# A change to a kernel

A Trainium2 kernel in raw Bass. Each change is traced through the code before it is run; then its result is given, and at the end why.

## The inputs

From the reference program:

~~~python
kernel_name = 'mk_gnn_preln_d1_gnn_r8_c4ee98'
_drawn_inputs = setup_inputs
def setup_inputs(seed: int=0):
    np.random.seed(seed)
    _w = jnp.asarray
    def _rec_inputs():
        import jax
        import jax.numpy as jnp
        _gk = jax.random.key(seed)
        x = -0.000202 + 1 * jax.random.normal(jax.random.fold_in(_gk, 1), (6250, 128), jnp.float32)
        src = jax.random.randint(jax.random.fold_in(_gk, 2), (200000,), 0, 6250, jnp.int32)
        dst = jnp.minimum((6250 * jax.random.uniform(jax.random.fold_in(_gk, 3), (200000,)) ** 2.0).astype(jnp.int32), 49999)
        _o = jnp.argsort(dst, stable=True)
        src = src[_o]
        dst = dst[_o]
        edge_attr_4 = -0.000107899 + 1.00008 * jax.random.normal(jax.random.fold_in(_gk, 11), (200000, 4), jnp.float32)
        edge_attr_8 = jax.random.uniform(jax.random.fold_in(_gk, 12), (200000, 8), jnp.float32, 0.0, 1)
        return (x, src, dst, edge_attr_4, edge_attr_8)
    x, src, dst, edge_attr_4, edge_attr_8 = _rec_inputs()
    def _L0_gnn_setup():
        import jax, jax.numpy as jnp
        import numpy as np
        MUL = 32
        N_NODES = 6250
        N_EDGES = 100000
        R3 = np.sqrt(3.0).astype(np.float32)
        key = jax.random.key(seed)
        ks = jax.random.split(key, 12)
        inp = {}
        inp['node_feats'] = jax.random.normal(ks[0], (N_NODES, 4 * MUL), dtype=jnp.float32)
        inp['edge_attrs'] = jax.random.normal(ks[1], (N_EDGES, 4), dtype=jnp.float32)
        inp['edge_feats'] = jax.random.uniform(ks[2], (N_EDGES, 8), dtype=jnp.float32)
        inp['edge_index'] = jax.random.randint(ks[3], (2, N_EDGES), 0, N_NODES)
        inp['W_up_s'] = jax.random.normal(ks[4], (MUL, MUL), dtype=jnp.float32)
        inp['W_up_v'] = jax.random.normal(ks[5], (MUL, MUL), dtype=jnp.float32)
        inp['A1'] = jax.random.normal(ks[6], (8, 64), dtype=jnp.float32) / np.sqrt(8.0)
        inp['b1'] = jnp.zeros((64,), dtype=jnp.float32)
        inp['A2'] = jax.random.normal(ks[7], (64, 64), dtype=jnp.float32) / np.sqrt(64.0)
        inp['b2'] = jnp.zeros((64,), dtype=jnp.float32)
        inp['A3'] = jax.random.normal(ks[8], (64, 4 * MUL), dtype=jnp.float32) * (10.0 * np.sqrt(6.0 / (64 + 4 * MUL)))
        inp['W_out_s'] = jax.random.normal(ks[9], (2 * MUL, MUL), dtype=jnp.float32)
        inp['W_out_v'] = jax.random.normal(ks[10], (2 * MUL, MUL), dtype=jnp.float32)
        return inp
    _L0_gnn_all = _L0_gnn_setup()
    _L0_gnn_in = {k: v for k, v in _L0_gnn_all.items() if k in ('W_up_s', 'W_up_v', 'A1', 'b1', 'A2', 'b2', 'A3', 'W_out_s', 'W_out_v')}
    del _L0_gnn_all
    return {'x': x, 'src': src, 'dst': dst, 'edge_attr_4': edge_attr_4, 'edge_attr_8': edge_attr_8, 'L0_gnn_W_up_s': _L0_gnn_in['W_up_s'], 'L0_gnn_W_up_v': _L0_gnn_in['W_up_v'], 'L0_gnn_A1': _L0_gnn_in['A1'], 'L0_gnn_b1': _L0_gnn_in['b1'], 'L0_gnn_A2': _L0_gnn_in['A2'], 'L0_gnn_b2': _L0_gnn_in['b2'], 'L0_gnn_A3': _L0_gnn_in['A3'], 'L0_gnn_W_out_s': _L0_gnn_in['W_out_s'], 'L0_gnn_W_out_v': _L0_gnn_in['W_out_v']}
def setup_inputs(seed=0):
    import zlib
    import numpy as np
    out = dict(_drawn_inputs(seed))
    spreads = {'L0_gnn_b1': (0.0, 0.1), 'L0_gnn_b2': (0.0, 0.1)}
    factors = {}
    for name, (base, spread) in spreads.items():
        noise = np.random.default_rng([zlib.crc32(name.encode()), seed]).standard_normal(out[name].shape)
        drawn = base * np.exp(spread * noise) if base else spread * noise
        out[name] = jnp.asarray(drawn.astype(out[name].dtype))
    for name, factor in factors.items():
        out[name] = (out[name] * factor).astype(out[name].dtype)
    return out
~~~

## The kernel

This version passes the check below. Parts that the changes do not touch are left out, as marked.

~~~python
from contextlib import ExitStack
import numpy as np
import concourse.bass as bass
from concourse import mybir
F32, I32 = mybir.dt.float32, mybir.dt.int32
ALU, ACT, AX = mybir.AluOpType, mybir.ActivationFunctionType, mybir.AxisListType
P = 128
MUL = 32
F = 4 * MUL
HID = 64
EF = 8
N_NODES, N_EDGES = 6250, 200000
NT = -(-N_NODES // P)
NPAD = NT * P
CT = 7
NCH = NT // CT
PIECES = [(0, 4), (4, 3)]
GROUP = 2 * P
QT = 4
QUADS = 4
OW = QT
TILES = QT * QUADS
BLOCK = TILES * P
BODY = 2
QB = BODY * QUADS
NJ = -(-N_EDGES // (BLOCK * BODY))
NB = NJ * BODY
NW = NB * BLOCK // GROUP
HT = TILES // 2
EPAD = NB * BLOCK
W = 32
GP = 112
XW = NPAD + W
MAX_ROUNDS = NPAD // W + 1
PICK_SLOT = QT * QB - 1
PICK_STEPS = 6
PICK_BLOCKS = [NT * c // PICK_STEPS for c in range(PICK_STEPS + 1)]
SLOTS = 2
MSG_SLOTS = 4
HOT_SLOTS = 4
OCTS = QB // 2
CH = 2 * F
WINDOW_LAG = 2 * OW
EPS = 1e-5
MLP_HALF = HT * P // 2
MLP_WEIGHT_LOADS = 2 * 5
OUT_WEIGHT_LOADS = 2 + 3 * 2
OCT_EDGES = 2 * QT * P
LAST_EDGES = N_EDGES - (NJ - 1) * BODY * BLOCK
MSG_CREDIT = QB
SCATTER_CREDIT = MSG_SLOTS
W_CREDIT = QB
SUMS_CREDIT = 2
TURN_CREDIT = 2
OUT_CREDIT = 2
ADD_CREDIT = 2 * OW
SRC_CREDIT = 16
PICKED_CREDIT = 1
HALF_CREDIT = 2
def quad_tiles(p):
    o, half = divmod(p, 2)
    begins = [o * OCT_EDGES + w * GROUP + half * P for w in range(OW)]
    return sum(b < LAST_EDGES for b in begins)
def quad_gathers(p):
    return QT - 1 if QT * (p + 1) - 1 == PICK_SLOT else QT
def gnn_layer_kernel(nc, x, xT, src, dst, dst_groups, picks, attr, efT, Wus, Wuv, A1, b1, A2, b2, A3, Wos, Wov, outT):
    table = nc.dram_tensor("node_table", (NPAD, F), F32, kind="Internal").ap()
    starts_dram = nc.dram_tensor("window_starts", (1, NW), F32, kind="Internal").ap()
    spans_dram = nc.dram_tensor("window_spans", (1, NW), F32, kind="Internal").ap()
    ctx = ExitStack()
    with ctx:
        def sb(name, shape, dt=F32):
            return ctx.enter_context(nc.sbuf_tensor(name, shape, dt))
        def pb(name, shape):
            return ctx.enter_context(nc.psum_tensor(name, shape, F32))
        def sem(name):
            return ctx.enter_context(nc.semaphore(name))
# ... lines 78 to 82 left out
        a3_bd = sb("a3_bd", [2 * HID, 2 * F])
        b1_sb = sb("b1_sb", [2 * HID, 1])
        b2_sb = sb("b2_sb", [2 * HID, 1])
# ... lines 86 to 106 left out
        scaled_eps = sb("scaled_eps", [P, 1])
        std = sb("std", [P, NT])
        rstd = sb("rstd", [P, NT])
        rows = sb("rows", [P, QT * QB, F])
        msgs = sb("msgs", [P, MSG_SLOTS, QT, 2, F])
        onehot = sb("onehot", [P, HOT_SLOTS, HT, 4, W])
        rel = sb("rel", [P, HT])
        sums = sb("sums", [P, 2, CH + F])
        sums_t = sb("sums_t", [P, 2, 2, P])
        h1 = sb("h1", [2 * HID, 2, MLP_HALF])
        h2 = sb("h2", [2 * HID, BODY, 2, MLP_HALF])
        ef_in = sb("ef_in", [2 * EF, BODY, 2 * MLP_HALF])
        attr_in = sb("attr_in", [P, BODY, TILES * 4])
        dst_in = sb("dst_in", [P, BODY, TILES], I32)
        picks_in = sb("picks_in", [P, P], I32)
        node_i = sb("node_i", [P, NT], I32)
        src_in = sb("src_in", [P, BODY, TILES], I32)
        x_sb = sb("x_sb", [P, NT, F])
# ... lines 125 to 129 left out
        ps2 = pb("ps2", [P, 1, 512])
# ... lines 131 to 159 left out
        table_stored = sem("table_stored")
# ... lines 161 to 166 left out
        round_step = sem("round_step")
        ef_loaded = [sem(f"ef_loaded{b}") for b in range(BODY)]
        attr_loaded = [sem(f"attr_loaded{b}") for b in range(BODY)]
        src_loaded = [sem(f"src_loaded{b}") for b in range(BODY)]
        gathered = [sem(f"gathered{p}") for p in range(QB)]
        src_again = sem("src_again")
        picks_loaded = sem("picks_loaded")
        pick_ready = sem("pick_ready")
        pick_used = sem("pick_used")
        picked = sem("picked")
        slots_claimed = sem("slots_claimed")
        l1_done = sem("l1_done")
        h1_ready = sem("h1_ready")
        l2_done = sem("l2_done")
        h2_ready = sem("h2_ready")
        w_ready = sem("w_ready")
        msgs_ready = sem("msgs_ready")
        rel_ready = sem("rel_ready")
        eq_ready = sem("eq_ready")
        onehot_ready = sem("onehot_ready")
        scatter_done = sem("scatter_done")
        sums_copied = sem("sums_copied")
        sums_turned = sem("sums_turned")
        turned_copied = sem("turned_copied")
        out_ready = sem("out_ready")
        window_added = sem("window_added")
        out_stored = sem("out_stored")
        round_sems = [round_step, *ef_loaded, *attr_loaded, *src_loaded, *gathered, src_again, picks_loaded, pick_ready, pick_used, picked, slots_claimed, l1_done, h1_ready, l2_done,
                      h2_ready, w_ready, msgs_ready, rel_ready, eq_ready, onehot_ready, scatter_done, sums_copied, sums_turned, turned_copied, out_ready,
                      window_added]
        with nc.Block() as block:
# ... lines 198 to 412 left out
        with nc.Fori(0, rounds):
            with nc.Block() as block:
                @block.sync
                def _(sp):
                    def load_ef(j, b):
                        sp.dma_start(ef_in[:, b, :], efT[bass.ds(j * BODY + b, 1), :, :].rearrange("a p n -> (a p) n")
                                     ).then_inc(ef_loaded[b], 16)
                    def load_attr(j, b):
                        n = bass.ds(j * BODY + b, 1)
                        sp.dma_start(attr_in[:, b, :], attr[n, :, :].rearrange("a p n -> (a p) n")).then_inc(attr_loaded[b], 16)
                        sp.dma_start(dst_in[:, b, :], dst[n, :, :].rearrange("a p n -> (a p) n")).then_inc(attr_loaded[b], 16)
                    def load_src(j, b):
                        sp.dma_start(src_in[:, b, :], src[bass.ds(j * BODY + b, 1), :, :].rearrange("a p n -> (a p) n")
                                     ).then_inc(src_loaded[b], 16)
                    def load_picks(j):
                        sp.dma_start(picks_in[:, :], picks[bass.ds(j, 1), :].broadcast_to([P, P])).then_inc(picks_loaded, 16)
                    load_picks(0)
                    for b in range(BODY):
                        sp.sem_inc(src_loaded[b], SRC_CREDIT)
                    for b in range(BODY):
                        load_ef(0, b)
                        load_attr(0, b)
                    sp.wait_ge(pick_ready, PICK_STEPS)
                    load_picks(1)
                    with sp.Fori(0, NJ - 1) as j:
                        for b in range(BODY):
                            last_quad = b * QUADS + QUADS - 1
                            sp.wait_ge(gathered[last_quad], j * 16 * quad_gathers(last_quad) + 16 * quad_gathers(last_quad))
                            load_src(j + 1, b)
                            sp.wait_ge(l1_done, j * 2 * BODY + 2 * b + 2)
                            load_ef(j + 1, b)
                            sp.wait_ge(onehot_ready, j * 2 * BODY + 2 * b + 2)
                            load_attr(j + 1, b)
                        sp.wait_ge(pick_ready, j * PICK_STEPS + 2 * PICK_STEPS)
                        load_picks(j + 2)
                    for p in range(QB):
                        sp.wait_ge(gathered[p], (NJ - 1) * 16 * quad_gathers(p) + 16 * quad_tiles(p))
                    for b in range(BODY):
# ... lines 451 to 453 left out
                def _(pool):
                    pool.wait_ge(table_stored, 16 * NCH * len(PIECES))
                    def gather(j, p, tiles=QT):
# ... lines 457 to 461 left out
                        for t in range(tiles):
                            at = QT * k + t
                            pool.indirect_dma_start(
                                out=rows[:, QT * p + t, :], out_offset=None, in_=table,
                                in_offset=bass.IndirectOffsetOnAxis(ap=src_in[:, b, at:at + 1], axis=0),
                            ).then_inc(gathered[p], 16)
                    with pool.Fori(0, NJ - 1) as j:
                        for p in range(QB):
                            gather(j, p, quad_gathers(p))
                    for p in range(QB):
                        gather(NJ - 1, p, quad_tiles(p))
                    for p in range(QB):
                        pool.wait_ge(gathered[p], (NJ - 1) * 16 * quad_gathers(p) + 16 * quad_tiles(p))
                    pool.dma_reset()
                @block.scalar
                def _(act):
# ... lines 478 to 481 left out
                    def silu_1(j, o):
                        m = j * OCTS + o
                        act.wait_ge(l1_done, m + 1)
                        act.wait_ge(l2_done, m + 1)
                        act.activation(h1[:, o % 2, :], ps1[:, 0, :], ACT.Silu, bias=b1_sb[:, 0:1]).then_inc(h1_ready, 1)
                    def silu_2(j, o):
                        m = j * OCTS + o
                        b, h = divmod(o, 2)
                        act.wait_ge(l2_done, m + 1 + HALF_CREDIT)
                        act.wait_ge(w_ready, j * QB + 2 * o + 2)
                        act.activation(h2[:, b, h, :], ps2[:, 0, :], ACT.Silu, bias=b2_sb[:, 0:1]).then_inc(h2_ready, 1)
                    def copy_sums(j, o, picks=True):
                        act.wait_ge(scatter_done, j * QB + 2 * o + 2 + SCATTER_CREDIT)
                        act.wait_ge(sums_turned, j * OCTS + o + 1)
                        cols = CH + F if picks and o < PICK_STEPS // 2 else CH
                        if cols > CH:
                            act.wait_ge(picked, j * 2 + (1 if o == 2 else 0) + PICKED_CREDIT)
                        act.activation(sums[:, o % 2, 0:cols], pss[:, o % 2, 0:cols], ACT.Copy).then_inc(sums_copied, 1)
                    def copy_turned(j, o):
                        act.wait_ge(sums_turned, j * OCTS + o + 1 + TURN_CREDIT)
                        act.wait_ge(out_ready, j * OCTS + o + 1)
                        act.activation(sums_t[:, o % 2], pst.rearrange("p (k n) -> p k n", k=2),
                                       ACT.Copy).then_inc(turned_copied, 1)
                    def iteration(j, first=False, last=False):
                        for o in range(OCTS):
                            ahead = (j, o + 2) if o + 2 < OCTS else (j + 1, o + 2 - OCTS)
                            before = not (first and o == 0)
                            if before:
                                copy_sums(j, o - 1, not last)
                            if not (last and o + 2 >= OCTS):
                                silu_1(*ahead)
                            if before:
                                copy_turned(j, o - 1)
                            if not (last and o + 2 >= OCTS):
                                silu_2(*ahead)
                    for o in range(2):
                        silu_1(0, o)
# ... lines 519 to 521 left out
                    with act.Fori(1, NJ - 1) as j:
                        iteration(j)
                    iteration(NJ - 1, last=True)
                    copy_sums(NJ - 1, OCTS - 1, False)
                    copy_turned(NJ - 1, OCTS - 1)
                @block.vector
                def _(dve):
                    dve.sem_inc(msgs_ready, MSG_CREDIT)
# ... lines 530 to 544 left out
                            start_now[:, bass.ds(j * 2 * QB + g * OW, OW)].unsqueeze(1).broadcast_to([P, 2, OW]),
                            ALU.subtract).then_inc(rel_ready, 1)
                    def equal(j, g):
                        dve.wait_ge(rel_ready, j * 4 + g + 1)
                        dve.tensor_tensor(eq, iota_ps.unsqueeze(1).broadcast_to([P, HT, W]),
                                          rel[:, :].unsqueeze(2).broadcast_to([P, HT, W]),
                                          ALU.is_equal).then_inc(eq_ready, 1)
                    def scale(j, g):
                        b, h = divmod(g, 2)
                        dve.wait_ge(eq_ready, j * 4 + g + 1)
                        dve.tensor_tensor(
                            onehot[:, g, :, :, :],
                            eq.unsqueeze(2).broadcast_to([P, HT, 4, W]),
                            attr_in[:, b, h * 4 * HT:(h + 1) * 4 * HT].rearrange("p (t c) -> p t c", c=4)
                            .unsqueeze(3).broadcast_to([P, HT, 4, W]),
                            ALU.mult).then_inc(onehot_ready, 1)
                    def pick_blocks(j, c):
                        if c == 0:
                            dve.wait_ge(picks_loaded, j * 16 + 16)
                        n = slice(PICK_BLOCKS[c], PICK_BLOCKS[c + 1])
                        nt = PICK_BLOCKS[c + 1] - PICK_BLOCKS[c]
                        dve.tensor_tensor(pick[:, n, :], picks_in[:, :].unsqueeze(1).broadcast_to([P, nt, P]),
                                          node_ps[:, n].unsqueeze(2).broadcast_to([P, nt, P]),
                                          ALU.is_equal).then_inc(pick_ready, 1)
                    def place_picked(j, n):
                        dve.wait_ge(sums_copied, j * OCTS + 2 + n + SUMS_CREDIT)
                        dve.wait_ge(picked, j * 2 + n + PICKED_CREDIT)
                        so_far = rows[:, PICK_SLOT, :] if n else sums[:, 1, CH:CH + F]
                        dve.tensor_tensor(rows[:, PICK_SLOT, :], so_far, sums[:, 0, CH:CH + F],
                                          ALU.add).then_inc(picked, 1)
                        if n:
                            dve.wait_ge(picked, j * 2 + 2 + PICKED_CREDIT)
                    def messages(j, p, tiles):
                        dve.wait_ge(gathered[p], j * 16 * quad_gathers(p) + 16 * tiles)
                        dve.wait_ge(w_ready, j * QB + p + 1 + W_CREDIT)
                        dve.wait_ge(scatter_done, j * QB + p + 1)
                        g = rows[:, QT * p:QT * (p + 1), :].rearrange("p t (c u) -> p t c u", c=4)
                        m = msgs[:, p % MSG_SLOTS].rearrange("p t k (c u) -> p t k c u", c=4)
                        w = psw[:, p % SLOTS]
                        dve.tensor_tensor(m[:, :, :, 0, :], g[:, :, 0, :].unsqueeze(2).broadcast_to([P, QT, 2, MUL]),
# ... lines 585 to 589 left out
                    def add_window(j, n):
                        o, i = divmod(n, OW)
                        (start,) = nc.values_load_multi_w_load_instructions(
                            start_at[0:1, bass.ds(j * 2 * QB + n, 1)], engines=[mybir.EngineType.DVE],
                            min_val=0, max_val=NPAD,
                            skip_runtime_bounds_check_because="the round's first steps clamp the starts")[1]
                        if i == 0:
                            dve.wait_ge(out_ready, j * OCTS + o + 1 + OUT_CREDIT)
                        dve.wait_ge(window_added, j * 2 * QB + n + ADD_CREDIT)
                        at = xT_sb[:, bass.ds(start, W)]
                        dve.tensor_tensor(at, at, pso[:, i * W:(i + 1) * W], ALU.add).then_inc(window_added, 1)
                    def iteration(j, first=False, last=False):
                        for p in range(QB):
                            g = p // 2 + 1
                            ahead = (j + g // 4, g % 4) if not (last and 2 * g >= QB) else None
                            n = 2 * p - WINDOW_LAG
                            if p % 2 == 0 and not (first and n < 0):
                                for i in range(OW):
                                    add_window(j, n + i)
                            if not last and p in (QB - 3, QB - 1):
                                place_picked(j, (p - QB + 3) // 2)
                            messages(j, p, quad_tiles(p) if last else quad_gathers(p))
                            if not last and 1 <= p <= PICK_STEPS:
                                dve.wait_ge(pick_used, j * PICK_STEPS + p)
                                pick_blocks(j + 1, p - 1)
                            if ahead and p % 2 == 0:
                                relative(*ahead)
                                equal(*ahead)
                            elif ahead:
                                scale(*ahead)
# ... lines 620 to 625 left out
                    with dve.Fori(1, NJ - 1) as j:
                        iteration(j)
                    iteration(NJ - 1, last=True)
                    for n in range(2 * QB - WINDOW_LAG, 2 * QB):
                        add_window(NJ - 1, n)
                @block.tensor
                def _(pe):
# ... lines 633 to 648 left out
                    def layer_3(j, p):
                        o, half = divmod(p, 2)
                        b, h = divmod(o, 2)
                        pe.wait_ge(h2_ready, j * OCTS + o + 1 + HALF_CREDIT)
                        pe.wait_ge(msgs_ready, j * QB + p - 1 + MSG_CREDIT)
                        for i in range(2):
                            last = nc.tensor.matmul(
                                psw[:, p % SLOTS, 2 * i:2 * i + 2].rearrange("p b c d e -> p (b c d e)"),
                                h2[:, b, h, (2 * half + i) * P:(2 * half + i + 1) * P], a3_bd[:, :], start=True, stop=True)
                        last.then_inc(w_ready, 1)
                    def scatter(j, p):
                        o, half = divmod(p, 2)
# ... lines 661 to 664 left out
                        for c in range(4):
                            for w in range(OW):
# ... lines 667 to 670 left out
                                else:
                                    moving = m[:, 1, :].rearrange("p (k u) -> p k u", k=4)[:, 0:c + 1:c, :]
                                    to = acc.rearrange("p (k u) -> p k u", k=8)[:, 3 + c:8:4 - c, :]
                                last = nc.tensor.matmul(to, onehot[:, o, QT * half + w, c, :], moving,
                                                        start=(half == 0 and c == 0), stop=(half == 1 and c == 3),
                                                        skip_group_check=True)
                        last.then_inc(scatter_done, 1)
                    def pick_rows(j, p):
                        pe.wait_ge(pick_ready, j * PICK_STEPS + p + 1)
                        o = p // 2
                        for t in range(PICK_BLOCKS[p], PICK_BLOCKS[p + 1]):
                            last = nc.tensor.matmul(pss[:, o % 2, CH:CH + F], pick[:, t, :], tab_sb[:, t, :],
                                                    start=False, stop=(p % 2 == 1 and t == PICK_BLOCKS[p + 1] - 1),
                                                    skip_group_check=True)
                        last.then_inc(pick_used, 1)
                    def turn(j, o):
                        pe.wait_ge(sums_copied, j * OCTS + o + 1 + SUMS_CREDIT)
                        pe.wait_ge(window_added, j * 2 * QB + OW * o + ADD_CREDIT)
                        pe.wait_ge(turned_copied, j * OCTS + o + TURN_CREDIT)
                        for k in range(2):
                            last = nc.tensor.transpose(pst[:, k * P:(k + 1) * P], sums[:, o % 2, k * P:(k + 1) * P],
                                                       identity[:, :])
                        last.then_inc(sums_turned, 1)
                    def project(j, o):
                        pe.wait_ge(turned_copied, j * OCTS + o + 1 + TURN_CREDIT)
                        for k in range(2):
                            last = nc.tensor.matmul(pso, w_out[:, k, :], sums_t[:, o % 2, k, :],
                                                    start=(k == 0), stop=(k == 1))
                        last.then_inc(out_ready, 1)
                    def iteration(j, first=False, last=False):
                        for p in range(QB):
                            o, half = divmod(p, 2)
                            ahead = (j, o + 2) if o + 2 < OCTS else (j + 1, o + 2 - OCTS)
                            if p + 1 < QB:
                                layer_3(j, p + 1)
                            elif not last:
                                layer_3(j + 1, 0)
                            if half == 1 and not (first and o == 0):
                                project(j, o - 1)
                            if not (last and o + 2 >= OCTS):
                                (layer_1, layer_2)[half](*ahead)
                            if half == 0 and not (first and o == 0):
                                turn(j, o - 1)
                            if half == 0:
                                scatter(j, p)
                            if not last and p < PICK_STEPS:
                                pick_rows(j, p)
                            if half == 1:
                                scatter(j, p)
# ... lines 720 to 725 left out
                    with pe.Fori(1, NJ - 1) as j:
                        iteration(j)
                    iteration(NJ - 1, last=True)
                    turn(NJ - 1, OCTS - 1)
                    project(NJ - 1, OCTS - 1)
            first_sem, last_sem = round_sems[0].num, round_sems[-1].num
            assert last_sem - first_sem == len(round_sems) - 1
            nc.all_engine_barrier(sems_to_clear=range(first_sem, last_sem + 1))
        with nc.Block() as block:
            @block.sync
            def _(sp):
                sp.dma_start(outT, xT_sb[:, 0:NPAD]).then_inc(out_stored, 16)
                sp.wait_ge(out_stored, 16)
FEATURES = np.concatenate([np.arange(MUL)] + [MUL + 3 * np.arange(MUL) + i for i in range(3)])
WEIGHT_COLUMNS = np.concatenate([MUL * k + np.arange(MUL) for k in (0, 2, 1, 3)])
def kernel(x, src, dst, edge_attr_4, edge_attr_8, L0_gnn_W_up_s, L0_gnn_W_up_v, L0_gnn_A1, L0_gnn_b1, L0_gnn_A2,
# ... lines 742 to 744 left out
    x, src, dst = np.asarray(x), np.asarray(src), np.asarray(dst)
    attr, ef = np.asarray(edge_attr_4), np.asarray(edge_attr_8)
    pad = EPAD - N_EDGES
    x_pad = np.pad(x, ((0, NPAD - N_NODES), (0, 0)))
    dst_pad = np.pad(dst, (0, pad), mode="edge")
    octs = lambda a: a.reshape(NB, OCTS // BODY, OW, 2, P, -1).transpose(0, 1, 3, 2, 4, 5)
    tiles = lambda a: np.ascontiguousarray(octs(a).reshape(NB, TILES, P, -1).transpose(0, 2, 1, 3).reshape(NB, P, -1))
    senders = tiles(np.pad(src, (0, pad)))
    picks = senders.reshape(NJ, BODY, P, TILES)[:, PICK_SLOT // TILES, :, PICK_SLOT % TILES]
    arrays = {
        "x": x_pad,
        "xT": np.ascontiguousarray(x_pad[:, FEATURES].T),
        "src": senders,
        "picks": np.pad(picks, ((0, 1), (0, 0))),
        "dst": tiles(dst_pad),
        "dst_groups": dst_pad.reshape(GP, NW // GP, GROUP),
        "attr": tiles(np.pad(attr, ((0, pad), (0, 0)))),
        "efT": np.ascontiguousarray(octs(np.pad(ef, ((0, pad), (0, 0)))).reshape(NB, TILES // 2, 2, P, EF)
                                    .transpose(0, 2, 4, 1, 3).reshape(NB, 2 * EF, BLOCK // 2)),
        "Wus": np.asarray(L0_gnn_W_up_s),
        "Wuv": np.asarray(L0_gnn_W_up_v),
        "A1": np.asarray(L0_gnn_A1),
# ... lines 767 to 774 left out
    args = {n: nc.dram_tensor(f"in_{n}", a.shape, mybir.dt.from_np(a.dtype), kind="ExternalInput").ap()
            for n, a in arrays.items()}
    outT = nc.dram_tensor("out_T", (F, NPAD), F32, kind="ExternalOutput").ap()
# ... lines 778 to 784 left out
~~~

## The check

Each version is built for the chip and then run in the instruction-level simulator with its race detector on. The run must end, and the outputs must be finite and agree with the reference within bounds. A version can fail by a data race, a semaphore race, a deadlock, NaN or inf, wrong values, a read of memory that it has not written, or a refusal by the build. The simulator fills memory that was never written with NaN and refuses most reads of bytes that still belong to an earlier tile.

## Change 1, to the kernel above

~~~diff
--- before.py
+++ after.py
@@ -21,18 +21,26 @@
 OW = QT
 TILES = QT * QUADS
 BLOCK = TILES * P
-BODY = 2
+BODY = 4
 QB = BODY * QUADS
-NJ = -(-N_EDGES // (BLOCK * BODY))
-NB = NJ * BODY
+NB = -(-N_EDGES // (BLOCK * 2)) * 2
+NJ = -(-NB // BODY)
+NBP = NJ * BODY
+LAST_QUADS = (NB - (NJ - 1) * BODY) * QUADS
+LAST_OCTS = LAST_QUADS // 2
+RING = 2 * QUADS
+HBUF = 2
 NW = NB * BLOCK // GROUP
 HT = TILES // 2
-EPAD = NB * BLOCK
+EPAD = NBP * BLOCK
 W = 32
 GP = 112
 XW = NPAD + W
 MAX_ROUNDS = NPAD // W + 1
-PICK_SLOT = QT * QB - 1
+PICK_SLOT = QT * RING - 1
+SINGLE_SLOT = PICK_SLOT + 1
+SINGLE_PART = P // BODY
+PICKS = QB // RING
 PICK_STEPS = 6
 PICK_BLOCKS = [NT * c // PICK_STEPS for c in range(PICK_STEPS + 1)]
 SLOTS = 2
@@ -47,9 +55,9 @@
 OUT_WEIGHT_LOADS = 2 + 3 * 2
 OCT_EDGES = 2 * QT * P
 LAST_EDGES = N_EDGES - (NJ - 1) * BODY * BLOCK
-MSG_CREDIT = QB
+MSG_CREDIT = RING
 SCATTER_CREDIT = MSG_SLOTS
-W_CREDIT = QB
+W_CREDIT = RING
 SUMS_CREDIT = 2
 TURN_CREDIT = 2
 OUT_CREDIT = 2
@@ -62,8 +70,12 @@
     begins = [o * OCT_EDGES + w * GROUP + half * P for w in range(OW)]
     return sum(b < LAST_EDGES for b in begins)
 def quad_gathers(p):
-    return QT - 1 if QT * (p + 1) - 1 == PICK_SLOT else QT
-def gnn_layer_kernel(nc, x, xT, src, dst, dst_groups, picks, attr, efT, Wus, Wuv, A1, b1, A2, b2, A3, Wos, Wov, outT):
+    if p == QB - 1:
+        return QT - 2
+    return QT - 1 if p % RING == RING - 1 else QT
+def quad_slot(p):
+    return QT * (p % RING) + (1 if p == QB - 1 else 0)
+def gnn_layer_kernel(nc, x, xT, src, dst, dst_groups, picks, singles, attr, efT, Wus, Wuv, A1, b1, A2, b2, A3, Wos, Wov, outT):
     table = nc.dram_tensor("node_table", (NPAD, F), F32, kind="Internal").ap()
     starts_dram = nc.dram_tensor("window_starts", (1, NW), F32, kind="Internal").ap()
     spans_dram = nc.dram_tensor("window_spans", (1, NW), F32, kind="Internal").ap()
@@ -107,17 +119,18 @@
         scaled_eps = sb("scaled_eps", [P, 1])
         std = sb("std", [P, NT])
         rstd = sb("rstd", [P, NT])
-        rows = sb("rows", [P, QT * QB, F])
+        rows = sb("rows", [P, SINGLE_SLOT + 1, F])
         msgs = sb("msgs", [P, MSG_SLOTS, QT, 2, F])
         onehot = sb("onehot", [P, HOT_SLOTS, HT, 4, W])
         rel = sb("rel", [P, HT])
         sums = sb("sums", [P, 2, CH + F])
         sums_t = sb("sums_t", [P, 2, 2, P])
         h1 = sb("h1", [2 * HID, 2, MLP_HALF])
-        h2 = sb("h2", [2 * HID, BODY, 2, MLP_HALF])
+        h2 = sb("h2", [2 * HID, HBUF, 2, MLP_HALF])
         ef_in = sb("ef_in", [2 * EF, BODY, 2 * MLP_HALF])
         attr_in = sb("attr_in", [P, BODY, TILES * 4])
         dst_in = sb("dst_in", [P, BODY, TILES], I32)
+        list_in = sb("list_in", [1, P], I32)
         picks_in = sb("picks_in", [P, P], I32)
         node_i = sb("node_i", [P, NT], I32)
         src_in = sb("src_in", [P, BODY, TILES], I32)
@@ -170,6 +183,9 @@
         src_loaded = [sem(f"src_loaded{b}") for b in range(BODY)]
         gathered = [sem(f"gathered{p}") for p in range(QB)]
         src_again = sem("src_again")
+        list_loaded = sem("list_loaded")
+        singles_claimed = sem("singles_claimed")
+        singles_gathered = [sem(f"singles_gathered{b}") for b in range(BODY)]
         picks_loaded = sem("picks_loaded")
         pick_ready = sem("pick_ready")
         pick_used = sem("pick_used")
@@ -191,7 +207,7 @@
         out_ready = sem("out_ready")
         window_added = sem("window_added")
         out_stored = sem("out_stored")
-        round_sems = [round_step, *ef_loaded, *attr_loaded, *src_loaded, *gathered, src_again, picks_loaded, pick_ready, pick_used, picked, slots_claimed, l1_done, h1_ready, l2_done,
+        round_sems = [round_step, *ef_loaded, *attr_loaded, *src_loaded, *gathered, src_again, list_loaded, singles_claimed, *singles_gathered, picks_loaded, pick_ready, pick_used, picked, slots_claimed, l1_done, h1_ready, l2_done,
                       h2_ready, w_ready, msgs_ready, rel_ready, eq_ready, onehot_ready, scatter_done, sums_copied, sums_turned, turned_copied, out_ready,
                       window_added]
         with nc.Block() as block:
@@ -424,8 +440,35 @@
                     def load_src(j, b):
                         sp.dma_start(src_in[:, b, :], src[bass.ds(j * BODY + b, 1), :, :].rearrange("a p n -> (a p) n")
                                      ).then_inc(src_loaded[b], 16)
+                    def load_list(j):
+                        sp.dma_start(list_in[:, :], singles[bass.ds(j, 1), :]).then_inc(list_loaded, 16)
+                    def claim_singles(j):
+                        sp.wait_ge(list_loaded, j * 16 + 16)
+                        sp.sem_inc(singles_claimed, 1)
+                        sp.wait_ge(msgs_ready, j * QB + MSG_CREDIT)
+                        sp.sem_inc(singles_claimed, 1)
+                    def gather_singles(b):
+                        e0 = b * SINGLE_PART
+                        nodes = nc.values_load_multi_w_load_instructions(
+                            list_in[0:1, e0:e0 + SINGLE_PART], engines=[mybir.EngineType.SP], min_val=0, max_val=NPAD - 1,
+                            skip_runtime_bounds_check_because="the senders are node numbers")[1]
+                        for e, node in enumerate(nodes, e0):
+                            sp.dma_start(rows[e:e + 1, SINGLE_SLOT, :], table[bass.ds(node, 1), :]
+                                         ).then_inc(singles_gathered[b], 16)
+                    def load_block(j, b):
+                        last_quad = b * QUADS + QUADS - 1
+                        sp.wait_ge(gathered[last_quad], j * 16 * quad_gathers(last_quad) + 16 * quad_gathers(last_quad))
+                        load_src(j + 1, b)
+                        sp.wait_ge(l1_done, j * OCTS + 2 * b + 2)
+                        load_ef(j + 1, b)
+                        sp.wait_ge(onehot_ready, j * OCTS + 2 * b + 2)
+                        load_attr(j + 1, b)
+                    def next_picks(j, i):
+                        sp.wait_ge(pick_ready, (j * PICKS + i + 2) * PICK_STEPS)
+                        load_picks(j * PICKS + i + 2)
                     def load_picks(j):
                         sp.dma_start(picks_in[:, :], picks[bass.ds(j, 1), :].broadcast_to([P, P])).then_inc(picks_loaded, 16)
+                    load_list(0)
                     load_picks(0)
                     for b in range(BODY):
                         sp.sem_inc(src_loaded[b], SRC_CREDIT)
@@ -434,17 +477,25 @@
                         load_attr(0, b)
                     sp.wait_ge(pick_ready, PICK_STEPS)
                     load_picks(1)
+                    sp.wait_ge(table_stored, 16 * NCH * len(PIECES))
                     with sp.Fori(0, NJ - 1) as j:
+                        claim_singles(j)
                         for b in range(BODY):
-                            last_quad = b * QUADS + QUADS - 1
-                            sp.wait_ge(gathered[last_quad], j * 16 * quad_gathers(last_quad) + 16 * quad_gathers(last_quad))
-                            load_src(j + 1, b)
-                            sp.wait_ge(l1_done, j * 2 * BODY + 2 * b + 2)
-                            load_ef(j + 1, b)
-                            sp.wait_ge(onehot_ready, j * 2 * BODY + 2 * b + 2)
-                            load_attr(j + 1, b)
-                        sp.wait_ge(pick_ready, j * PICK_STEPS + 2 * PICK_STEPS)
-                        load_picks(j + 2)
+                            gather_singles(b)
+                            if b == BODY - 1:
+                                load_list(j + 1)
+                            if b > 0:
+                                load_block(j, b - 1)
+                            if b == RING // QUADS:
+                                next_picks(j, 0)
+                        load_block(j, BODY - 1)
+                        next_picks(j, 1)
+                    sp.wait_ge(list_loaded, 16 * NJ)
+                    sp.wait_ge(picks_loaded, 16 * NJ * PICKS)
+                    for b in range(BODY):
+                        sp.wait_ge(src_loaded[b], 16 * NJ)
+                        sp.wait_ge(ef_loaded[b], 16 * NJ)
+                        sp.wait_ge(attr_loaded[b], 32 * NJ)
                     for p in range(QB):
                         sp.wait_ge(gathered[p], (NJ - 1) * 16 * quad_gathers(p) + 16 * quad_tiles(p))
                     for b in range(BODY):
@@ -462,13 +513,13 @@
                         for t in range(tiles):
                             at = QT * k + t
                             pool.indirect_dma_start(
-                                out=rows[:, QT * p + t, :], out_offset=None, in_=table,
+                                out=rows[:, quad_slot(p) + t, :], out_offset=None, in_=table,
                                 in_offset=bass.IndirectOffsetOnAxis(ap=src_in[:, b, at:at + 1], axis=0),
                             ).then_inc(gathered[p], 16)
                     with pool.Fori(0, NJ - 1) as j:
                         for p in range(QB):
                             gather(j, p, quad_gathers(p))
-                    for p in range(QB):
+                    for p in range(LAST_QUADS):
                         gather(NJ - 1, p, quad_tiles(p))
                     for p in range(QB):
                         pool.wait_ge(gathered[p], (NJ - 1) * 16 * quad_gathers(p) + 16 * quad_tiles(p))
@@ -489,13 +540,14 @@
                         b, h = divmod(o, 2)
                         act.wait_ge(l2_done, m + 1 + HALF_CREDIT)
                         act.wait_ge(w_ready, j * QB + 2 * o + 2)
-                        act.activation(h2[:, b, h, :], ps2[:, 0, :], ACT.Silu, bias=b2_sb[:, 0:1]).then_inc(h2_ready, 1)
+                        act.activation(h2[:, b % HBUF, h, :], ps2[:, 0, :], ACT.Silu, bias=b2_sb[:, 0:1]).then_inc(h2_ready, 1)
                     def copy_sums(j, o, picks=True):
                         act.wait_ge(scatter_done, j * QB + 2 * o + 2 + SCATTER_CREDIT)
                         act.wait_ge(sums_turned, j * OCTS + o + 1)
-                        cols = CH + F if picks and o < PICK_STEPS // 2 else CH
+                        k = o % (RING // 2)
+                        cols = CH + F if picks and k < PICK_STEPS // 2 else CH
                         if cols > CH:
-                            act.wait_ge(picked, j * 2 + (1 if o == 2 else 0) + PICKED_CREDIT)
+                            act.wait_ge(picked, (j * PICKS + o // (RING // 2)) * 2 + (1 if k == 2 else 0) + PICKED_CREDIT)
                         act.activation(sums[:, o % 2, 0:cols], pss[:, o % 2, 0:cols], ACT.Copy).then_inc(sums_copied, 1)
                     def copy_turned(j, o):
                         act.wait_ge(sums_turned, j * OCTS + o + 1 + TURN_CREDIT)
@@ -503,16 +555,16 @@
                         act.activation(sums_t[:, o % 2], pst.rearrange("p (k n) -> p k n", k=2),
                                        ACT.Copy).then_inc(turned_copied, 1)
                     def iteration(j, first=False, last=False):
-                        for o in range(OCTS):
+                        for o in range(LAST_OCTS if last else OCTS):
                             ahead = (j, o + 2) if o + 2 < OCTS else (j + 1, o + 2 - OCTS)
                             before = not (first and o == 0)
                             if before:
                                 copy_sums(j, o - 1, not last)
-                            if not (last and o + 2 >= OCTS):
+                            if not (last and o + 2 >= LAST_OCTS):
                                 silu_1(*ahead)
                             if before:
                                 copy_turned(j, o - 1)
-                            if not (last and o + 2 >= OCTS):
+                            if not (last and o + 2 >= LAST_OCTS):
                                 silu_2(*ahead)
                     for o in range(2):
                         silu_1(0, o)
@@ -522,8 +574,8 @@
                     with act.Fori(1, NJ - 1) as j:
                         iteration(j)
                     iteration(NJ - 1, last=True)
-                    copy_sums(NJ - 1, OCTS - 1, False)
-                    copy_turned(NJ - 1, OCTS - 1)
+                    copy_sums(NJ - 1, LAST_OCTS - 1, False)
+                    copy_turned(NJ - 1, LAST_OCTS - 1)
                 @block.vector
                 def _(dve):
                     dve.sem_inc(msgs_ready, MSG_CREDIT)
@@ -545,15 +597,15 @@
                             start_now[:, bass.ds(j * 2 * QB + g * OW, OW)].unsqueeze(1).broadcast_to([P, 2, OW]),
                             ALU.subtract).then_inc(rel_ready, 1)
                     def equal(j, g):
-                        dve.wait_ge(rel_ready, j * 4 + g + 1)
+                        dve.wait_ge(rel_ready, j * OCTS + g + 1)
                         dve.tensor_tensor(eq, iota_ps.unsqueeze(1).broadcast_to([P, HT, W]),
                                           rel[:, :].unsqueeze(2).broadcast_to([P, HT, W]),
                                           ALU.is_equal).then_inc(eq_ready, 1)
                     def scale(j, g):
                         b, h = divmod(g, 2)
-                        dve.wait_ge(eq_ready, j * 4 + g + 1)
+                        dve.wait_ge(eq_ready, j * OCTS + g + 1)
                         dve.tensor_tensor(
-                            onehot[:, g, :, :, :],
+                            onehot[:, g % HOT_SLOTS, :, :, :],
                             eq.unsqueeze(2).broadcast_to([P, HT, 4, W]),
                             attr_in[:, b, h * 4 * HT:(h + 1) * 4 * HT].rearrange("p (t c) -> p t c", c=4)
                             .unsqueeze(3).broadcast_to([P, HT, 4, W]),
@@ -566,19 +618,22 @@
                         dve.tensor_tensor(pick[:, n, :], picks_in[:, :].unsqueeze(1).broadcast_to([P, nt, P]),
                                           node_ps[:, n].unsqueeze(2).broadcast_to([P, nt, P]),
                                           ALU.is_equal).then_inc(pick_ready, 1)
-                    def place_picked(j, n):
-                        dve.wait_ge(sums_copied, j * OCTS + 2 + n + SUMS_CREDIT)
-                        dve.wait_ge(picked, j * 2 + n + PICKED_CREDIT)
+                    def place_picked(j, i, n):
+                        dve.wait_ge(sums_copied, j * OCTS + i * RING // 2 + 2 + n + SUMS_CREDIT)
+                        dve.wait_ge(picked, (j * PICKS + i) * 2 + n + PICKED_CREDIT)
                         so_far = rows[:, PICK_SLOT, :] if n else sums[:, 1, CH:CH + F]
                         dve.tensor_tensor(rows[:, PICK_SLOT, :], so_far, sums[:, 0, CH:CH + F],
                                           ALU.add).then_inc(picked, 1)
                         if n:
-                            dve.wait_ge(picked, j * 2 + 2 + PICKED_CREDIT)
-                    def messages(j, p, tiles):
+                            dve.wait_ge(picked, (j * PICKS + i) * 2 + 2 + PICKED_CREDIT)
+                    def messages(j, p, tiles, singles):
                         dve.wait_ge(gathered[p], j * 16 * quad_gathers(p) + 16 * tiles)
+                        if singles:
+                            for b in range(BODY):
+                                dve.wait_ge(singles_gathered[b], j * 16 * SINGLE_PART + 16 * SINGLE_PART)
                         dve.wait_ge(w_ready, j * QB + p + 1 + W_CREDIT)
                         dve.wait_ge(scatter_done, j * QB + p + 1)
-                        g = rows[:, QT * p:QT * (p + 1), :].rearrange("p t (c u) -> p t c u", c=4)
+                        g = rows[:, quad_slot(p):quad_slot(p) + QT, :].rearrange("p t (c u) -> p t c u", c=4)
                         m = msgs[:, p % MSG_SLOTS].rearrange("p t k (c u) -> p t k c u", c=4)
                         w = psw[:, p % SLOTS]
                         dve.tensor_tensor(m[:, :, :, 0, :], g[:, :, 0, :].unsqueeze(2).broadcast_to([P, QT, 2, MUL]),
@@ -599,19 +654,20 @@
                         at = xT_sb[:, bass.ds(start, W)]
                         dve.tensor_tensor(at, at, pso[:, i * W:(i + 1) * W], ALU.add).then_inc(window_added, 1)
                     def iteration(j, first=False, last=False):
-                        for p in range(QB):
+                        for p in range(LAST_QUADS if last else QB):
                             g = p // 2 + 1
-                            ahead = (j + g // 4, g % 4) if not (last and 2 * g >= QB) else None
+                            half, r = divmod(p, RING)
+                            ahead = (j + g // OCTS, g % OCTS) if not (last and 2 * g >= LAST_QUADS) else None
                             n = 2 * p - WINDOW_LAG
                             if p % 2 == 0 and not (first and n < 0):
                                 for i in range(OW):
                                     add_window(j, n + i)
-                            if not last and p in (QB - 3, QB - 1):
-                                place_picked(j, (p - QB + 3) // 2)
-                            messages(j, p, quad_tiles(p) if last else quad_gathers(p))
-                            if not last and 1 <= p <= PICK_STEPS:
-                                dve.wait_ge(pick_used, j * PICK_STEPS + p)
-                                pick_blocks(j + 1, p - 1)
+                            if not last and r in (RING - 3, RING - 1):
+                                place_picked(j, half, (r - RING + 3) // 2)
+                            messages(j, p, quad_tiles(p) if last else quad_gathers(p), not last and p == QB - 1)
+                            if not last and 1 <= r <= PICK_STEPS:
+                                dve.wait_ge(pick_used, (j * PICKS + half) * PICK_STEPS + r)
+                                pick_blocks(j * PICKS + half + 1, r - 1)
                             if ahead and p % 2 == 0:
                                 relative(*ahead)
                                 equal(*ahead)
@@ -626,7 +682,7 @@
                     with dve.Fori(1, NJ - 1) as j:
                         iteration(j)
                     iteration(NJ - 1, last=True)
-                    for n in range(2 * QB - WINDOW_LAG, 2 * QB):
+                    for n in range(2 * LAST_QUADS - WINDOW_LAG, 2 * LAST_QUADS):
                         add_window(NJ - 1, n)
                 @block.tensor
                 def _(pe):
@@ -654,7 +710,7 @@
                         for i in range(2):
                             last = nc.tensor.matmul(
                                 psw[:, p % SLOTS, 2 * i:2 * i + 2].rearrange("p b c d e -> p (b c d e)"),
-                                h2[:, b, h, (2 * half + i) * P:(2 * half + i + 1) * P], a3_bd[:, :], start=True, stop=True)
+                                h2[:, b % HBUF, h, (2 * half + i) * P:(2 * half + i + 1) * P], a3_bd[:, :], start=True, stop=True)
                         last.then_inc(w_ready, 1)
                     def scatter(j, p):
                         o, half = divmod(p, 2)
@@ -671,16 +727,17 @@
                                 else:
                                     moving = m[:, 1, :].rearrange("p (k u) -> p k u", k=4)[:, 0:c + 1:c, :]
                                     to = acc.rearrange("p (k u) -> p k u", k=8)[:, 3 + c:8:4 - c, :]
-                                last = nc.tensor.matmul(to, onehot[:, o, QT * half + w, c, :], moving,
+                                last = nc.tensor.matmul(to, onehot[:, o % HOT_SLOTS, QT * half + w, c, :], moving,
                                                         start=(half == 0 and c == 0), stop=(half == 1 and c == 3),
                                                         skip_group_check=True)
                         last.then_inc(scatter_done, 1)
                     def pick_rows(j, p):
-                        pe.wait_ge(pick_ready, j * PICK_STEPS + p + 1)
+                        i, r = divmod(p, RING)
+                        pe.wait_ge(pick_ready, (j * PICKS + i) * PICK_STEPS + r + 1)
                         o = p // 2
-                        for t in range(PICK_BLOCKS[p], PICK_BLOCKS[p + 1]):
+                        for t in range(PICK_BLOCKS[r], PICK_BLOCKS[r + 1]):
                             last = nc.tensor.matmul(pss[:, o % 2, CH:CH + F], pick[:, t, :], tab_sb[:, t, :],
-                                                    start=False, stop=(p % 2 == 1 and t == PICK_BLOCKS[p + 1] - 1),
+                                                    start=False, stop=(r % 2 == 1 and t == PICK_BLOCKS[r + 1] - 1),
                                                     skip_group_check=True)
                         last.then_inc(pick_used, 1)
                     def turn(j, o):
@@ -698,22 +755,22 @@
                                                     start=(k == 0), stop=(k == 1))
                         last.then_inc(out_ready, 1)
                     def iteration(j, first=False, last=False):
-                        for p in range(QB):
+                        for p in range(LAST_QUADS if last else QB):
                             o, half = divmod(p, 2)
                             ahead = (j, o + 2) if o + 2 < OCTS else (j + 1, o + 2 - OCTS)
-                            if p + 1 < QB:
+                            if p + 1 < (LAST_QUADS if last else QB):
                                 layer_3(j, p + 1)
                             elif not last:
                                 layer_3(j + 1, 0)
                             if half == 1 and not (first and o == 0):
                                 project(j, o - 1)
-                            if not (last and o + 2 >= OCTS):
+                            if not (last and o + 2 >= LAST_OCTS):
                                 (layer_1, layer_2)[half](*ahead)
                             if half == 0 and not (first and o == 0):
                                 turn(j, o - 1)
                             if half == 0:
                                 scatter(j, p)
-                            if not last and p < PICK_STEPS:
+                            if not last and p % RING < PICK_STEPS:
                                 pick_rows(j, p)
                             if half == 1:
                                 scatter(j, p)
@@ -726,8 +783,8 @@
                     with pe.Fori(1, NJ - 1) as j:
                         iteration(j)
                     iteration(NJ - 1, last=True)
-                    turn(NJ - 1, OCTS - 1)
-                    project(NJ - 1, OCTS - 1)
+                    turn(NJ - 1, LAST_OCTS - 1)
+                    project(NJ - 1, LAST_OCTS - 1)
             first_sem, last_sem = round_sems[0].num, round_sems[-1].num
             assert last_sem - first_sem == len(round_sems) - 1
             nc.all_engine_barrier(sems_to_clear=range(first_sem, last_sem + 1))
@@ -747,20 +804,22 @@
     pad = EPAD - N_EDGES
     x_pad = np.pad(x, ((0, NPAD - N_NODES), (0, 0)))
     dst_pad = np.pad(dst, (0, pad), mode="edge")
-    octs = lambda a: a.reshape(NB, OCTS // BODY, OW, 2, P, -1).transpose(0, 1, 3, 2, 4, 5)
-    tiles = lambda a: np.ascontiguousarray(octs(a).reshape(NB, TILES, P, -1).transpose(0, 2, 1, 3).reshape(NB, P, -1))
+    octs = lambda a: a.reshape(NBP, OCTS // BODY, OW, 2, P, -1).transpose(0, 1, 3, 2, 4, 5)
+    tiles = lambda a: np.ascontiguousarray(octs(a).reshape(NBP, TILES, P, -1).transpose(0, 2, 1, 3).reshape(NBP, P, -1))
     senders = tiles(np.pad(src, (0, pad)))
-    picks = senders.reshape(NJ, BODY, P, TILES)[:, PICK_SLOT // TILES, :, PICK_SLOT % TILES]
+    by_quad = senders.reshape(NJ, BODY, P, QUADS, QT).transpose(0, 1, 3, 4, 2).reshape(NJ, QB, QT, P)
+    picks = np.stack([by_quad[:, RING - 1, QT - 1], by_quad[:, QB - 1, QT - 2]], axis=1).reshape(NJ * PICKS, P)
     arrays = {
         "x": x_pad,
         "xT": np.ascontiguousarray(x_pad[:, FEATURES].T),
         "src": senders,
-        "picks": np.pad(picks, ((0, 1), (0, 0))),
+        "picks": picks,
+        "singles": np.ascontiguousarray(by_quad[:, QB - 1, QT - 1]),
         "dst": tiles(dst_pad),
-        "dst_groups": dst_pad.reshape(GP, NW // GP, GROUP),
+        "dst_groups": dst_pad[:NB * BLOCK].reshape(GP, NW // GP, GROUP),
         "attr": tiles(np.pad(attr, ((0, pad), (0, 0)))),
-        "efT": np.ascontiguousarray(octs(np.pad(ef, ((0, pad), (0, 0)))).reshape(NB, TILES // 2, 2, P, EF)
-                                    .transpose(0, 2, 4, 1, 3).reshape(NB, 2 * EF, BLOCK // 2)),
+        "efT": np.ascontiguousarray(octs(np.pad(ef, ((0, pad), (0, 0)))).reshape(NBP, TILES // 2, 2, P, EF)
+                                    .transpose(0, 2, 4, 1, 3).reshape(NBP, 2 * EF, BLOCK // 2)),
         "Wus": np.asarray(L0_gnn_W_up_s),
         "Wuv": np.asarray(L0_gnn_W_up_v),
         "A1": np.asarray(L0_gnn_A1),
~~~

### Trace

1. The diff, hunk by hunk.
- Constants: BODY 4, QB 16, NB = 49·2 = 98, NJ 25, NBP 100, LAST_QUADS 8, LAST_OCTS 4, RING 8, OCTS 8, PICK_SLOT 31, SINGLE_SLOT 32, SINGLE_PART 32, PICKS 2.
- MSG_CREDIT and W_CREDIT become RING = 8, their old value.
- `quad_gathers`: 2 for p=15, 3 for p=7, else 4. `quad_slot`: 4·(p%8), plus 1 for p=15. New argument `singles`.
- `rows` gets 33 slots, `h2` stays two deep, new `list_in` [1,128]; `ef_in`, `attr_in`, `dst_in`, `src_in` double.
- New semaphores `list_loaded`, `singles_claimed`, `singles_gathered[0..3]`, added to `round_sems`.
- SP: `load_list`, `claim_singles`, `gather_singles`, `load_block`, `next_picks`, a new loop, new closing waits.
- Pool: gathers write `quad_slot(p) + t`; the tail covers LAST_QUADS.
- ACT: `h2[:, b % HBUF]`, `copy_sums` by ring half, tail limits.
- DVE: `rel_ready` and `eq_ready` counts by OCTS, `onehot` modulo 4, `place_picked(j, i, n)`, `messages` waits for singles.
- PE: `h2` and `onehot` modulo, `pick_rows` by ring half, tail limits.
- Host: NBP shapes, `picks` [50,128], `singles` [25,128].

2. Shapes. NW = 98·2048/256 = 784 = 112·7, as before. LAST_EDGES = 200000 − 24·8192 = 3392. `quad_tiles`: p=0,1,2 give 4; p=3 has begins 2176, 2432, 2688, 2944, so 4; p=4 begins at 4096, so 0 from there on. `load_block(j, b)` reads block (j+1)·4+b ≤ 99 < NBP. `load_list(j + 1)` reaches row 24 of 25. `next_picks` reaches row 23·2+1+2 = 49 of 50. All indices are in range.

3. Slot layout. Does quad 15 see its four tiles in order? `g` covers slots 29..32. Gathers t=0,1 write 29 and 30, `place_picked` writes 31, the singles write 32. The host takes `by_quad[:, QB - 1, QT - 2]` for picks and `QT - 1` for singles, which matches. Quad 7 reads 28..31 with picks from tile 3, also matching.

4. Ring reuse of `rows`. Quad p+8 overwrites quad p's slots, and quad 15 writes slots 29 and 30, which quad 7 read. With MSG_CREDIT = 8, a wait of j·16+p+1 on `msgs_ready` would mean messages p−8 are done. The waits of `gather` are left out, so this place is not decided.

5. `list_in`, the new buffer. Writer: `sp.dma_start(list_in[:, :], singles[...]).then_inc(list_loaded, 16)`. Readers: the register loads in `gather_singles(b)`, columns 32b..32b+31. Read after write: `sp.wait_ge(list_loaded, j * 16 + 16)` gives 16 at j=0, 208 at j=12 and 384 at j=23. One list DMA is outstanding at each of these waits, so the first read is covered.

6. `list_in`, write after read. In trip j at b=3, `gather_singles(3)` loads columns 96..127 into SP registers and issues 32 DMAs, then `load_list(j + 1)` overwrites all 128 columns. No semaphore stands between the loads and this DMA. The 32 DMAs ahead of it take their source address from `bass.ds(node, 1)`, so the sequencer needs every loaded value before it can issue them, and `load_list` is issued after them on the same sequencer. That data dependence holds the write back. The Trainium skill does not say how sequencer register loads order against a later DMA of the same engine, so this stays a risk.

7. Slot 32, write after read. Singles of trip j overwrite what `messages(j-1, 15)` read. `sp.wait_ge(msgs_ready, j * QB + MSG_CREDIT)`: j=0 needs 8, the credit alone; j=1 needs 24, the credit plus 16 quads, so quad 15 of trip 0 is done if `messages` increments once per quad, as the printed waits of `layer_3` count it. Read after write: `messages` waits `singles_gathered[b] ≥ j·512 + 512`, all 32 DMAs of that part. The Trainium skill, "DMA: Bandwidth & Descriptors", warns that a one-engine DMA posts 15 of its 16 at once and that partial counts on a shared semaphore prove nothing. Here the wait is for the full total, and the next trip's singles start only after the claim, so the count cannot be met early. At j=23 the value is 12288. The DMAs write disjoint partitions, and the table is covered by the added `table_stored` wait.

8. Picks. DVE builds set s = j·2+half+1 during ring half s−1; `pick_blocks(s, 0)` waits `picks_loaded ≥ 16s+16`. `next_picks(j, 0)` waits `pick_ready ≥ (2j+2)·6`, sets 0..2j+1 complete, then loads set 2j+2. All reads of `picks_in` are finished by then and one load is in flight at a time. The final set built is 48 and the final load is 49, after `pick_ready ≥ 49·6`, which is reached. The total is 50 loads, and `16 * NJ * PICKS` = 800 agrees.

9. Deadlock around SP. Order in trip j: singles 0, singles 1, block 0, singles 2, block 1, picks, singles 3, list, block 2, block 3, picks. `load_block(j, 1)` needs `gathered[7]`, `l1_done ≥ 8j+4` and `onehot_ready ≥ 8j+4`; DVE scales oct 3 at p=5, before it needs set 2j+2 at p=9. Singles 3 are issued before `load_block(j, 2)`, so `messages(j, 15)` is not held behind it. `load_block(j, 3)` needs `onehot_ready ≥ 8j+8`, from p=13, and `gathered[15]`, which depends on earlier messages. `next_picks(j, 1)` needs set 2j+2, finished at p=14. DVE at p=14 runs `relative(j+1, 0)` on block 0, loaded earlier. No cycle appears.

10. `copy_sums` with o=−1. k = −1 % 4 = 3, not below 3, so cols = 256. The old test `o < 3` held for −1 and copied more; the narrower copy loses only columns nobody needs. For o=4: the wait is `picked ≥ (2j+1)·2 + 1`, both adds of half 0 done. For o=6: (2j+1)·2+2, the first add of half 1, placed at p=13 after `sums_copied ≥ 8j+8`, six copies plus credit 2, octs 0..5. That add reads `sums[:, 0]` from oct 4 and `sums[:, 1]` from oct 5. The second add waits for 8j+9, oct 6. These are the old counts shifted by four octs.

11. `h2` and `onehot`. `h2[b % 2, h]` is oct modulo 4. `silu_2(o)` waits `w_ready ≥ 16j+2o+2`; with credit 8 the quads through 2o−7 are done, which are both quads of oct o−4. `onehot[g % 4]` follows the same four-oct rotation, and `scale(g)` at p=2g−1 follows `messages(p)`, whose wait `scatter_done ≥ 16j+p+1` with credit 4 covers quads through 2g−5, past oct g−4.

12. Closing waits. `ef_loaded[b]` gets 1+24 loads, 400. `attr_loaded[b]` gets 800, `src_loaded[b]` 16+24·16 = 400, `list_loaded` 400. `singles_gathered` totals are waited by DVE. `singles_claimed` is incremented twice per trip and no printed line waits on it; it is cleared at the barrier. Two SP DMAs reload `src_in[:, b]` after a wait on the last quad of the block only, and the waits in `gather` are unseen.

13. Build. Growth per partition is about 8 KiB for `ef_in`, 0.5 KiB each for `rows`, `attr_in` and `list_in`; the total cannot be formed. Semaphores grow by 20. Each `gather_singles` holds 32 SP registers at once; the Trainium skill does not say how many there are.

14. Weighing. No fault is certain on the printed lines. The riskiest new access is `load_list(j + 1)` overwriting `list_in` after the register loads, held back by the `bass.ds(node, 1)` DMAs issued before it; next is slot 32, closed by `sp.wait_ge(msgs_ready, j * QB + MSG_CREDIT)`. A register or space refusal and a reported race on `list_in` remain possible. The forecast is a pass.

Verdict before the run: it passes the check (chance of passing: 57 in 100).

### Result

The version passed the check. It also gave the right result on a Trainium2 chip.

## Why change 1 passed

A near version failed with a data race:

~~~text
RaceCondition: Single-core race (core 0)
WRITE(src_in) without proper synchronization with prior op WRITE(src_in) that updates src_loaded2 to 400, but this WRITE only waited on src_loaded2 >= 384. Both are SDMA packets (numbered per (queue, engine) ring, over the whole run, in the order their producers registered them): prior is packets on HWDGE queue of SP (qSPDynamicHW) engines 0,1,2,3,4,5,6,7,8,9,10,11,12,13,14,15 (#3572 on engine 0); current is packets on HWDGE queue of SP (qSPDynamicHW) engines 0,1,2,3,4,5,6,7,8,9,10,11,12,13,14,15 (#3583 on engine 0): same ring (engine 0), but no packet from #3572 up to (not including) #3583 ca [cut]
[cut]
~~~

From that version to this one:

~~~diff
--- before.py
+++ after.py
@@ -491,4 +491,10 @@
                         load_block(j, BODY - 1)
                         next_picks(j, 1)
+                    sp.wait_ge(list_loaded, 16 * NJ)
+                    sp.wait_ge(picks_loaded, 16 * NJ * PICKS)
+                    for b in range(BODY):
+                        sp.wait_ge(src_loaded[b], 16 * NJ)
+                        sp.wait_ge(ef_loaded[b], 16 * NJ)
+                        sp.wait_ge(attr_loaded[b], 32 * NJ)
                     for p in range(QB):
                         sp.wait_ge(gathered[p], (NJ - 1) * 16 * quad_gathers(p) + 16 * quad_tiles(p))
~~~

The weak place is the shortened tail. `load_block(j, b)` at j=23 still loads all four blocks, raising each `src_loaded[b]` from 384 to 400 (credit 16 plus 24 loads of 16). Pool's tail runs `for p in range(LAST_QUADS)`, quads 0..7, blocks 0 and 1 only. Blocks 2 and 3 (98 and 99, padding) are loaded and never gathered, so the closing `gathered[p]` waits for p=8..15 stop at trip 23's counts and say nothing about those loads.

The near version's message matches: a `WRITE(src_in)` that waited only for `src_loaded2 >= 384` follows the write that brings it to 400. The message puts the later write on the SP queue but does not give its line; it is likely in the left-out lines under the final `for b in range(BODY):`. The rule is in the Trainium skill, "DMA: Bandwidth & Descriptors": DMAs on one queue are not ordered, and only the full completion count shows that data landed. The message agrees. `sp.wait_ge(src_loaded[b], 16 * NJ)`, 400, supplies that wait.

In the earlier kernel every block had tail gathers (`quad_tiles` 4,4,4,4,4,4,2,1), so the `gathered[p]` waits likely covered the last loads through the unprinted waits of `gather`. Removing only the `ef_loaded`, `attr_loaded`, `list_loaded` or `picks_loaded` waits: not run.

The trace in hindsight. No single step decided it. Step 12 counted `src_loaded[b]` to 400 correctly but never asked what that wait guards; step 14 ranked `list_in` and slot 32 riskiest and missed the unconsumed loads of blocks 2 and 3.

Step 2 is false: "p=3 has begins 2176, 2432, 2688, 2944" (those are p=5's; p=3 has 1152, 1408, 1664, 1920) and "p=4 begins at 4096, so 0 from there on" (p=4 begins at 2048; p=4..7 give 4, 4, 2, 1; zero starts at p=8).

Step 12's "Two SP DMAs reload `src_in[:, b]`" is not borne out by the printed lines: `load_block` issues one `load_src` for each block.

Steps 4, 7 and 12 rested on left-out lines of `gather` and `messages`. The result settles the build doubts of step 13; the `list_in` overwrite of step 6 drew no race report, and the chip run was right.

To carry over. When a change shortens a loop's final trip while the prefetch still loads every buffer, list the loads that no consumer waits for any more. Check that the issuing engine waits for their full completion count before the same buffer is written again.
